# A change to a kernel

A Trainium2 kernel in raw Bass. Each change is traced through the code before it is run; then its result is given, and at the end why.

## The inputs

From the reference program:

~~~python
kernel_name = 'mk_xattn_ffn_d2_seqx_r8_b511b6'
~~~

The reference program's inputs, by name, type and shape:

~~~text
x: float32 [4, 256, 128]
ctx_1024: float32 [4, 512, 128]
mask_BxSxS2_bf1: bool [4, 256, 512]
mask_Bx1xSxS2_ik1: int32 [4, 1, 256, 512]
L0_xattn_Wq: float32 [128, 128]
L0_xattn_Wkv: float32 [128, 256]
L0_xattn_Wo: float32 [128, 128]
L0_ffn_W_r: float32 [128, 128]
L0_ffn_W_k: float32 [128, 128]
L0_ffn_W_v: float32 [128, 128]
L0_ffn_mu_r: float32 [128]
L0_ffn_mu_k: float32 [128]
L1_xattn_wQ_w: float32 [128, 128]
L1_xattn_wQ_b: float32 [128]
L1_xattn_wK_w: float32 [128, 128]
L1_xattn_wK_b: float32 [128]
L1_xattn_wV_w: float32 [128, 128]
L1_xattn_wV_b: float32 [128]
L1_xattn_wO_w: float32 [128, 128]
L1_xattn_wO_b: float32 [128]
L1_ffn_router_w: float32 [8, 128]
L1_ffn_gate_w: float32 [8, 352, 128]
L1_ffn_up_w: float32 [8, 352, 128]
L1_ffn_down_w: float32 [8, 128, 352]
~~~

## The kernel

This version passes the check below. Parts that the changes do not touch are left out, as marked.

~~~python
import concourse.bass as bass
from concourse import mybir
from contextlib import ExitStack
F32 = mybir.dt.float32
BF16 = mybir.dt.bfloat16
I32 = mybir.dt.int32
U32 = mybir.dt.uint32
ALU = mybir.AluOpType
ACT = mybir.ActivationFunctionType
AX_X = mybir.AxisListType.X
P = 128
B, SQ, SK, D = 4, 256, 512, 128
QT, KT = SQ // P, SK // P
TILES = B * QT
TOK = B * SQ
H0, D0 = 2, 64
H1, D1 = 16, 8
SPLIT = 3
ROWS = SPLIT * SPLIT * D1
GH = 4
GROUPS = H1 // GH
UNITS = B * GROUPS
MROWS = 2 * GH
R = MROWS + ROWS
E, I = 8, 352
ITILES = [(0, 128), (128, 128), (256, 96)]
HALF = P // 2
PHASE_BATCHES = (range(B // 2), range(B // 2, B))
PHASE_TOK = tuple(SQ * len(bs) for bs in PHASE_BATCHES)
PHASE_STEPS = tuple((E + (n - E) // HALF + 1) // 2 for n in PHASE_TOK)
PHASE_AT = (0, PHASE_STEPS[0])
STEPS = sum(PHASE_STEPS)
BIN_HALVES = tuple(n // HALF for n in PHASE_TOK)
BINS_ROWS = tuple(HALF * (E * n + 2 * k - n) for n, k in zip(BIN_HALVES, PHASE_STEPS))
EXPERT = 2 * I + 3 * D
STAGES = 7
STAGES_SOONER = 3
BIG = float(2 ** 32)
EPS = 1e-5
VW = D1 + 1
ROW = 2 * D + 1
NO_TOKEN = 1 << 20
YBUFS = 8
W_SIZES = [("Wq0", 128), ("Wk0", 128), ("Wv0", 128), ("Wo0", 256), ("Wr", 128), ("Wk", 128), ("Wv", 128),
           ("wQ", 128), ("wK", 128), ("wV", 128), ("wO", 128), ("router", E), ("mu_r", 1), ("mu_k", 1),
           ("bQ", 1), ("bK", 1), ("bV", 128), ("bO", 128)]
W_FIRST = 3 * 128
C_SIZES = [("ident", 128), ("tri", 128), ("rank8", 64), ("floor8", 64), ("thresholds", E * BIN_HALVES[0]), ("upto", 64), ("bins", QT * E),
           ("ids", TILES), ("row0", PHASE_STEPS[0]), ("slot_tile", 2 * PHASE_STEPS[0] * E)]
C_FIRST = 128
def columns(sizes):
    at, out = 0, {}
    for name, n in sizes:
        out[name] = (at, at + n)
        at += n
    return out, at
WCOL, WTOT = columns(W_SIZES)
CCOL, CTOT = columns(C_SIZES)
N0 = B * H0 * QT
SLOTS = N0 + 2
PLACE = {name: "A" for name in ("lnT", "q", "PV", "l2T", "rr", "vv", "l3T", "wO", "nT", "lg")}
PLACE |= {name: "M" for name in ("k0_", "wo", "kk", "fm", "oT", "pos", "Q")}
PLACE |= {name: "T" for name in ("v0_", "K", "V")}
MOVED = {}
AHEAD = 2
EARLY_AT = {"Q": 13, "parts": 13, "n0": -7, "q": -5, "k0_": -5, "PV": 5, "kk": 9, "wo": 6, "s2": 6, "n2": 7, "fm": 8, "n3": 12, "l2T": 8}
LATE_AT = {"k2": 9, "V": 4, "l3T": 12, "s0": -8, "rr": 9, "lnT": -6, "v0_": 2, "vv": 11, "s3": 11, "K": 3}
def beside0(offsets, extra):
    out = {u: list(extra.get(u, ())) for u in range(SLOTS)}
    for name, at in offsets.items():
        for b in range(AHEAD if at < 0 else 0, B):
            if 0 <= 4 * b + at < SLOTS:
                out[4 * b + at].append((name, b))
    return out
EARLY0 = beside0(EARLY_AT, {2: [("mix", 0)]})
LATE0 = beside0(LATE_AT, {5: [("c1k", 0)], 7: [("c1", 0)], 9: [("c1k", 1)], 10: [("c1", 1)], 13: [("c1k", 2), ("c1", 2)],
                          14: [("c1k", 3), ("c1", 3)]})
FIRST_Q = {15: (0, 4), 16: (4, 8), 17: (8, 12)}
LEAD = 6
BINS_FILLED_AT = {(2, 0): 0, (8, 0): 1}
BESIDE1 = {
    (0, 0): [("wo", 3)], (0, 1): [("s2", 3)], (0, 2): [("vv", 2)],
    (1, 0): [("s3", 2), ("n2", 3)], (1, 1): [("n3", 2)], (1, 2): [("l3T", 2)], (1, 3): [("l2T", 3)],
    (2, 1): [("Q", 2)], (2, 2): [("rr", 3)],
    (3, 0): [("parts", 2)], (3, 1): [("kk", 3)],
    (4, 0): [("k2", 3)], (4, 1): [("fm", 3)], (4, 2): [("vv", 3)],
    (5, 0): [("s3", 3)], (5, 1): [("oT", 0), ("n3", 3)], (5, 2): [("l3T", 3)], (5, 3): [("wO", 0)],
    (6, 0): [("s4", 0)], (6, 1): [("Q", 3)],
    (7, 0): [("n4", 0)], (7, 1): [("parts", 3)], (7, 2): [("nT", 0)], (7, 3): [("lg", 0)], (8, 0): [("hot", 0)], (8, 1): [("pos", 0)],
    (9, 1): [("oT", 1)], (9, 2): [("wO", 1)], (10, 0): [("s4", 1)], (11, 0): [("n4", 1)], (11, 2): [("nT", 1)],
    (11, 3): [("lg", 1)], (12, 0): [("hot", 1)], (12, 1): [("pos", 1)],
    (13, 1): [("oT", 2)], (13, 2): [("wO", 2)], (13, 3): [("s4", 2)], (14, 0): [("n4", 2)], (14, 2): [("nT", 2), ("tabA", 0), ("tabB", 0)],
    (14, 3): [("lg", 2)], (15, 0): [("hot", 2)], (15, 1): [("pos", 2)],
}
BESIDE2 = {(0, 0): [("oT", 3)], (0, 2): [("wO", 3), ("s4", 3)], (1, 0): [("n4", 3)], (1, 2): [("nT", 3)], (2, 0): [("lg", 3), ("hot", 3)],
           (2, 2): [("pos", 3)], (3, 0): [("tabA", 1)], (3, 2): [("tabB", 1)]}
ROWS_SOONER = PHASE_STEPS[0]
ROWS_IN_AT = {4: (8, 9), 5: (10,), 6: (11, 12), 7: (13,), 8: (14,), 9: (15,)}
def experts_parts():
    return [(s, part) for s in range(-2, STEPS + 1) for part in range(3)]
def phase_of(b):
    return b // len(PHASE_BATCHES[0])
def scores_at(u):
    return (u + 4, u + 5) if u % 2 == 0 and u + 4 < N0 else ()
def jobs_in_order():
    jobs = [("lnT0", "A"), ("k0_0", "M"), ("q0", "A")] + [(f"S{v}", f"S{v}") for v in range(4)]
    jobs += [("lnT1", "A"), ("k0_1", "M"), ("q1", "A")]
    for u in range(SLOTS):
        jobs += [(f"S{v}", f"S{v % 4}") for v in scores_at(u)]
        jobs += [(f"{n}{b}", PLACE[n]) for n, b in EARLY0[u] if n in PLACE]
        if u < N0:
            jobs.append((f"T{u}", f"T{u % 2}"))
        jobs += [(f"{n}{b}", PLACE[n].replace("T", f"T{(u + 1) % 2}")) for n, b in LATE0[u] if n in PLACE]
        jobs += [(f"QS{n}", f"S{n % 4}") for n in range(*FIRST_Q.get(u, (0, 0)))]
    jobs.append(("X0", "M"))
    for u in range(UNITS):
        for j in range(GH):
            if j == 1 and u >= 1:
                jobs.append((f"W{u - 1}", "A"))
            if j == 2 and u + 1 < UNITS:
                jobs.append((f"X{u + 1}", "M"))
            if j == 3 and u >= 1:
                jobs.append((f"O{u - 1}", "M"))
            jobs += [(f"{n}{b}", MOVED.get((n, b), PLACE[n])) for n, b in BESIDE1.get((u, j), []) if n in PLACE]
    jobs += [(f"W{UNITS - 1}", "A"), (f"O{UNITS - 1}", "M")]
    for at in experts_parts():
        jobs += [(f"{n}{b}", "M") for n, b in BESIDE2.get(at, []) if n in PLACE]
    return jobs
def placed(jobs):
    used, out = {}, {}
    for name, at in jobs:
        out[name] = (at, used.get(at, 0))
        used[at] = used.get(at, 0) + 1
    return out, used
JOBS, JOBS_AT = placed(jobs_in_order())
def norms_in_order():
    out = [("s0", 0), ("s0", 1)]
    for u in range(SLOTS):
        out += [n for n in EARLY0[u] + LATE0[u] if n[0] in ("s0", "s2", "s3")]
    for w in range(UNITS):
        for j in range(GH):
            out += [n for n in BESIDE1.get((w, j), []) if n[0] in ("s2", "s3", "s4")]
    return out + [n for at in experts_parts() for n in BESIDE2.get(at, []) if n[0] == "s4"]
NORM = {name: k + 1 for k, name in enumerate(norms_in_order())}
SCALED_BY_POOL = {("n3", 2), ("n2", 3), ("n3", 3), ("n4", 0), ("n4", 1), ("n4", 2)}
NORM_OF = {"n0": "s0", "n2": "s2", "n3": "s3", "n4": "s4"}
def build(nc, x_d, ctxT_d, m0_d, m1_d, m1k_d, w_d, moe_d, c_d, sel_d, out_d):
    scrK = nc.dram_tensor("k_parts_dram", (B, SPLIT, P, SK), BF16, kind="Internal").ap()
    scrQ = nc.dram_tensor("q_parts_dram", (B, SPLIT, P, SQ), BF16, kind="Internal").ap()
    bins_d = [nc.dram_tensor(f"binned{ph}_dram", (n, ROW), F32, kind="Internal").ap() for ph, n in enumerate(BINS_ROWS)]
    with ExitStack() as ctx:
        def sb(name, shape, dt=F32):
            return ctx.enter_context(nc.sbuf_tensor(name, shape, dt))[:]
        def sem(name):
            return ctx.enter_context(nc.semaphore(name))
        ps = ctx.enter_context(nc.psum_tensor("banks", [P, 8, 512], F32))[:]
        PLACES = {f"S{k}": ps[:, k, :] for k in range(4)} | {f"T{k}": ps[:, 4 + k, :] for k in range(2)}
        PLACES |= {"A": ps[:, 6, :], "M": ps[:, 7, :]}
        k_raw = sb("k_region", [P, 16384])
        q_raw = sb("q_region", [P, 8192])
        p_raw = sb("p_region", [P, 8192])
        c_raw = sb("ctx_region", [P, 2048])
        m0b = sb("mask0_bias", [P, TILES * SK], BF16)
        m1b = sb("mask1_bias", [P, TILES, SK], BF16)
        m1kb = sb("mask1_bias_by_key", [P, B * KT, SQ], BF16)
        v1 = sb("values1", [P, B * KT, H1, VW])
        junk = sb("scores_unused", [P, 2, SK], BF16)
        row = sb("token_rows", [P, TILES, ROW])
        lnT = sb("normed_T", [P, TOK])
        w = sb("weights", [P, WTOT])
        cst = sb("constants", [P, CTOT])
        identB = sb("ident_bf", [P, P], BF16)
        onesB = sb("ones_bf", [P, P], BF16)
        triB = sb("tri_bf", [P, P], BF16)
        binsB = sb("bins_bf", [P, QT * E], BF16)
        mixed = sb("mixed_weights", [P, 4, P])
        ln2T = sb("normed2_T", [P, SQ + 1])
        kact = sb("key_act", [P, SQ])
        gate = sb("gate", [P, QT, D])
        fq = sb("some_key", [P, 2, SQ])
        ln3T = sb("normed3_T", [P, SQ])
        q_rest = sb("q_split_rest", [P, SQ])
        q_parts = sb("q_split_parts", [P, SPLIT, SQ], BF16)
        stats = sb("ln_stats", [P, TILES, 6])
        mv = sb("ln_mean_var", [P, TILES, 2])
        rstd = sb("ln_rstd", [P, TILES])
        veps = sb("ln_var_eps", [P, TILES])
        mhalf = sb("minus_half", [P, TILES])
        omu = sb("one_minus_mu", [P, 2])
        mn0 = sb("min0", [P, N0])
        den0 = sb("sum0", [P, N0])
        rd0 = sb("inv_sum0", [P, N0])
        mx1 = sb("max1", [P, 2, QT, GH])
        nm1 = sb("neg_max1_parts", [P, 2, QT, 2, GH], BF16)
        rden = sb("inv_sum1", [P, 2, QT, GH])
        def W(name):
            return w[:, WCOL[name][0]:WCOL[name][1]]
        def C(name):
            return cst[:, CCOL[name][0]:CCOL[name][1]]
        def x(t):
            return row[:, t, D:2 * D]
        def ln(t):
            return row[:, t, 0:D]
        ident = C("ident")
        kst = k_raw.bitcast(BF16)
        qst = q_raw.bitcast(BF16)
        q0T = q_raw[:, 0:1024]
        m0u = q_raw[:, 1024:2048].bitcast(m0_d.dtype)
# ... lines 209 to 239 left out
        m1_in, m1k_in = sem("m1_in"), sem("m1k_in")
        full = {k: sem(f"place_full_{k}") for k in PLACES}
        free = {k: sem(f"place_free_{k}") for k in PLACES}
        const_bf, tri_set, ones_set, mix_done, row0_set = sem("const_bf"), sem("tri_set"), sem("ones_set"), sem("mix_done"), sem("row0_set")
        ln0_done, ln2_done, ln3_done, ln4_done = sem("ln0_done"), sem("ln2_done"), sem("ln3_done"), sem("ln4_done")
# ... lines 245 to 257 left out
        negmax1 = sem("negmax1")
# ... lines 259 to 271 left out
        def bank(job):
            return PLACES[JOBS[job][0]]
        def half(job):
            return bank(job)[:, 0:SQ]
        def claim(eng, job):
            k, before = JOBS[job]
            if before:
                eng.wait_ge(free[k], before)
        def arrived(eng, job):
            k, before = JOBS[job]
            eng.wait_ge(full[k], before + 1)
        def filled(ins, job):
            ins.then_inc(full[JOBS[job][0]], 1)
        def emptied(ins, job):
            ins.then_inc(free[JOBS[job][0]], 1)
        def copied(eng, job):
            k, before = JOBS[job]
            eng.wait_ge(free[k], before + 1)
        def pipeline(step, first=-2, end=STEPS + 1):
            for s in range(first, end):
                step(s, s % 2, lambda n: 0 <= n < STEPS)
        @block.sync
        def _(sp):
            def rows_of(b):
                return x_d.rearrange("(t p) c -> p t c", p=P)[:, QT * b:QT * (b + 1), :]
            def context(b):
                sp.dma_start(c_raw[:, b * SK:(b + 1) * SK], ctxT_d[:, b * SK:(b + 1) * SK]).then_inc(ctx_in[b], 16)
# ... lines 299 to 311 left out
            def keys_out(b):
                sp.wait_ge(k_split, b + 1)
                sp.dma_start(scrK[b].rearrange("i p n -> p i n"), k_parts[:, b % 2, :, :]).then_inc(k_wr, 16)
            def keys_back(b):
                sp.wait_ge(k_wr, 16 * (b + 1))
                sp.dma_start(k_raw[0:MROWS, b * 4096:(b + 1) * 4096].rearrange("p (u n) -> p u n", u=GROUPS),
                             sel_d[0:MROWS, :].unsqueeze(1).broadcast_to([MROWS, GROUPS, GH * SK // 2])).then_inc(k_in[b], 16)
                sp.dma_start(kst[MROWS:R, b * H1 * SK:(b + 1) * H1 * SK],
                             scrK[b].rearrange("i (d h) n -> (i d) (h n)", h=H1).unsqueeze(1)
                             .broadcast_to([SPLIT * D1, SPLIT, H1 * SK])).then_inc(k_in[b], 16)
            def queries_out(b):
                sp.dma_start(q_raw[0:MROWS, b * 2048:(b + 1) * 2048].rearrange("p (u n) -> p u n", u=2),
                             sel_d[MROWS:2 * MROWS, :].unsqueeze(1).broadcast_to([MROWS, 2, 1024])).then_inc(q_in[b], 16)
                sp.wait_ge(q_split, b + 1)
                sp.dma_start(scrQ[b].rearrange("j p n -> p j n"), q_parts).then_inc(q_wr, 16)
                sp.wait_ge(q_wr, 16 * (b + 1))
                for i in range(SPLIT):
                    at = MROWS + i * SPLIT * D1
                    sp.dma_start(qst[at:at + SPLIT * D1, b * H1 * SQ:(b + 1) * H1 * SQ],
                                 scrQ[b].rearrange("j (d h) n -> d j (h n)", h=H1)).then_inc(q_in[b], 16)
            keys_out(0)
# ... lines 333 to 353 left out
            def whose(ph, steps):
                lo = PHASE_STEPS[ph] + steps[0] - PHASE_AT[ph]
                _, r = nc.values_load_multi_w_load_instructions(experts[ph][:, lo:lo + len(steps)], engines=[sp.engine], min_val=0,
                                                                max_val=E - 1,
                                                                skip_runtime_bounds_check_because="the table is clamped to it")
                for k, s in enumerate(steps):
                    second[s] = r[k]
            def weights_in(s):
                if s >= STAGES:
                    sp.wait_ge(y_ready, s - STAGES + 1)
                sp.dma_start(stage[:, s % STAGES, :], moe_d[:, bass.ds(second[s] * EXPERT, EXPERT)]).then_inc(staged[s % STAGES], 16)
# ... lines 365 to 368 left out
            whose(0, range(STAGES_SOONER, PHASE_STEPS[0]))
            sp.wait_ge(st_ready, UNITS * GH)
            for s in range(STAGES_SOONER, PHASE_STEPS[0]):
                weights_in(s)
# ... lines 373 to 383 left out
            def inverse_root(what, b):
                pool.wait_ge(var_ready, NORM[what, b])
                ts = slice(QT * b, QT * (b + 1))
                g.tensor_tensor(rstd[:, ts], veps[:, ts], mhalf[:, ts], ALU.pow).then_inc(rstd_ready, 1)
                kind = {"s2": "n2", "s3": "n3", "s4": "n4"}.get(what)
                if (kind, b) in SCALED_BY_POOL:
                    pool.wait_ge(rstd_ready, NORM[what, b])
                    for t in range(QT * b, QT * (b + 1)):
                        last = g.tensor_scalar(ln(t), x(t), mv[:, t, 0:1], rstd[:, t:t + 1], ALU.subtract, ALU.mult)
                    last.then_inc({"n2": ln2_done, "n3": ln3_done, "n4": ln4_done}[kind], 1)
            def mask0(t):
                c = slice(t * SK, (t + 1) * SK)
                pool.wait_ge(m0_in[t // QT], 16)
                g.tensor_scalar(m0b[:, c], m0u[:, c], 1.0, -3.4e38, ALU.subtract, ALU.mult).then_inc(m0_conv, 1)
            def split_keys(b):
                f, p = k_rest, k_parts[:, b % 2]
                copied(pool, f"K{b}")
                if b >= 2:
                    pool.wait_ge(k_wr, 16 * (b - 1))
                g.tensor_copy(p[:, 0, :], f).then_inc(k_part, 1)
                pool.wait_ge(k_part, 3 * b + 1)
                g.tensor_tensor(f, f, p[:, 0, :], ALU.subtract).then_inc(k_part, 1)
                pool.wait_ge(k_part, 3 * b + 2)
                g.tensor_copy(p[:, 1, :], f).then_inc(k_part, 1)
                pool.wait_ge(k_part, 3 * b + 3)
                g.tensor_tensor(p[:, 2, :], f, p[:, 1, :], ALU.subtract).then_inc(k_split, 1)
            def output_bias(b):
                pool.wait_ge(w_in, 16)
                pool.wait_ge(ln3_done, b + 1)
                xs = row[:, QT * b:QT * (b + 1), D:2 * D]
                g.tensor_tensor(xs, xs, W("bO").unsqueeze(1).broadcast_to([P, QT, D]), ALU.add).then_inc(xb_done, 1)
# ... lines 415 to 454 left out
            def scatter(b):
                pool.wait_ge(ln4_done, b + 1)
                pool.wait_ge(slot_done, b + 1)
                pool.wait_ge(bins_blank[phase_of(b)], 16)
                for t in range(QT * b, QT * (b + 1)):
                    g.indirect_dma_start(bins_d[phase_of(b)], bass.IndirectOffsetOnAxis(ap=slot_u[:, t:t + 1], axis=0),
                                         row[:, t, :], None).then_inc(scattered, 16)
            def rows_in(s):
                ph = 0 if s < PHASE_AT[1] else 1
                pool.wait_ge(rows_done, 2 * (ph + 1))
                pool.wait_ge(scattered, 16 * QT * (PHASE_BATCHES[ph][-1] + 1))
                g.indirect_dma_start(gin[:, s, :], None, bins_d[ph], bass.IndirectOffsetOnAxis(ap=row_at[:, s:s + 1], axis=0))\
                    .then_inc(gin_in[s], 16)
# ... lines 468 to 493 left out
        def _(act):
            a = nc.scalar
            def masks_in(b):
                act.dma_start(m0u[:, b * QT * SK:(b + 1) * QT * SK], m0_d[:, b * QT * SK:(b + 1) * QT * SK]).then_inc(m0_in[b], 16)
            def tokens(b):
                return slice(b * SQ, (b + 1) * SQ)
            def beside(kind, b):
                job = f"{kind}{b}"
                if kind == "lnT":
                    arrived(act, job)
                    emptied(a.activation(lnT[:, tokens(b)], half(job), ACT.Copy), job)
                if kind == "q":
                    arrived(act, job)
                    emptied(a.activation(q0T[:, tokens(b)], half(job), ACT.Copy, scale=-float(D0) ** -0.5), job)
                if kind == "k0_":
                    arrived(act, job)
                    emptied(a.activation(k0T[:, b * SK:(b + 1) * SK], bank(job), ACT.Copy), job)
                if kind == "v0_":
                    arrived(act, job)
                    emptied(a.activation(v0[:, b * KT:(b + 1) * KT, :], bank(job).rearrange("p (t c) -> p t c", t=KT), ACT.Copy), job)
                if kind == "K":
                    arrived(act, job)
                    if b >= 1:
                        act.wait_ge(k_split, b)
                    emptied(a.activation(k_rest, bank(job), ACT.Identity, bias=W("bK")), job)
                if kind == "l2T":
                    arrived(act, job)
                    act.wait_ge(row0_set, 1)
                    emptied(a.activation(ln2T[:, 1:SQ + 1], half(job), ACT.Copy), job)
                if kind == "PV":
                    arrived(act, job)
                    emptied(a.activation(lnT[:, tokens(b)], half(job), ACT.Copy), job)
                if kind == "kk":
                    arrived(act, job)
                    if b >= 1:
                        arrived(act, f"vv{b - 1}")
                    emptied(a.activation(kact, half(job), ACT.Relu), job)
                if kind == "rr":
                    arrived(act, job)
                    emptied(a.activation(gate, half(job).rearrange("p (t c) -> p t c", t=QT), ACT.Tanh, scale=0.5), job)
                if kind == "l3T":
                    arrived(act, job)
                    emptied(a.activation(ln3T, half(job), ACT.Copy), job)
                if kind == "oT":
                    arrived(act, job)
                    emptied(a.activation(lnT[:, tokens(b)], half(job), ACT.Copy), job)
                if kind == "nT":
                    arrived(act, job)
                    emptied(a.activation(n3T[:, tokens(b)], half(job), ACT.Copy), job)
            for b in range(B):
                masks_in(b)
            def weights0(u):
                copied(act, f"S{u}")
                a.activation(pr0[:, u % 8, :], pr0[:, u % 8, :], ACT.Exp, bias=mn0[:, u:u + 1], scale=-1.0,
                             accum_out=den0[:, u:u + 1]).then_inc(exp0, 1)
            def weights0_by_key(u):
                b, q, h = u // 4, u // 2 % 2, u % 2
                arrived(act, f"T{u}")
                if b >= 2:
                    arrived(act, f"PV{b - 2}")
                emptied(a.activation(pt0[:, b % 2, h, :, q * P:(q + 1) * P], bank(f"T{u}").rearrange("p (t q) -> p t q", t=KT),
                                     ACT.Copy), f"T{u}")
# ... lines 556 to 567 left out
            def minus_max_rows(u):
                arrived(act, f"X{u}")
                src = half(f"X{u}")[:, 0:P].bitcast(BF16)[0:MROWS, :]
                dst = qst[0:MROWS, u * GH * SQ:(u + 1) * GH * SQ].rearrange("p (j q) -> p j q", j=GH)
                emptied(a.activation(dst, src.unsqueeze(1).broadcast_to([MROWS, GH, SQ]), ACT.Copy), f"X{u}")
            def copy_out(u):
                arrived(act, f"W{u}")
                if u >= 2:
                    arrived(act, f"O{u - 2}")
                emptied(a.activation(osb[:, u % 2, :], half(f"W{u}"), ACT.Copy), f"W{u}")
            def exps(u, j):
                n = 4 * u + j
                act.wait_ge(st_ready, n + 1)
                if j == 0 and u >= 2:
                    arrived(act, f"W{u - 2}")
                c = 2 * (j % 2)
                a.activation(pt[:, u % 2, j, :, :].rearrange("p (c t) q -> p c (t q)", c=2), ps[:, c:c + 2, :],
                             ACT.Exp, scale=float(D1) ** -0.5).then_inc(exp1, 1)
            minus_max_rows(0)
            for u in range(UNITS):
                for j in range(GH):
                    if j == 2 and u >= 1:
                        copy_out(u - 1)
                    if (u, j) in BINS_FILLED_AT:
# ... lines 592 to 595 left out
                    exps(u, j)
                    if j == 2 and u + 1 < UNITS:
                        minus_max_rows(u + 1)
                    for kind, b in BESIDE1.get((u, j), []):
                        beside(kind, b)
            def step(s, par, there):
                nxt = par ^ 1
                if there(s + 1):
                    act.wait_ge(gu_ready, s + 2)
                    if s >= 1:
                        act.wait_ge(h_done, s)
                    a.activation(eg[:, nxt, :], ps[:, 4 - 2 * nxt, 0:I], ACT.Tanh, scale=0.5).then_inc(eg_done, 1)
                if there(s + 2):
                    act.wait_ge(gT_ready, s + 3)
                    if s >= 0:
                        act.wait_ge(gu_ready, s + 1)
                    a.activation(ginT[:, par, :], ps[:, 0, 0:P], ACT.Copy).then_inc(gT_copied, 1)
                for kind, b in BESIDE2.get((s, 0), []):
                    beside(kind, b)
                if there(s):
# ... lines 616 to 618 left out
                    for n, (c, rows) in enumerate(ITILES):
                        last = a.activation(hT[0:rows, par, n * P:(n + 1) * P], ps[0:rows, 1, n * P:(n + 1) * P], ACT.Copy,
                                            scale=0.5)
                    last.then_inc(hT_copied, 1)
                for kind, b in BESIDE2.get((s, 1), []) + BESIDE2.get((s, 2), []):
                    beside(kind, b)
            pipeline(step, -2, 0)
            copy_out(UNITS - 1)
            pipeline(step, 0)
        @block.vector
        def _(dve):
            v = nc.vector
            steps = [0]
            def chain(ins):
                steps[0] += 1
                ins.then_inc(dve_step, 1)
                dve.wait_ge(dve_step, steps[0])
            def layer_stats(ts):
                for t in ts:
                    last = v.bn_stats(stats[:, t, :], x(t))
                chain(last)
                for t in ts:
                    last = v.bn_aggr(mv[:, t, :], stats[:, t, :])
                chain(last)
                return v.tensor_scalar(veps[:, ts[0]:ts[-1] + 1], mv[:, ts[0]:ts[-1] + 1, 1], EPS, None, ALU.add)
            def layer_scale(what, b, done):
                dve.wait_ge(rstd_ready, NORM[NORM_OF[what], b])
                for t in range(QT * b, QT * (b + 1)):
                    last = v.tensor_scalar(ln(t), x(t), mv[:, t, 0:1], rstd[:, t:t + 1], ALU.subtract, ALU.mult)
                last.then_inc(done, 1)
            def beside(kind, b):
# ... lines 650 to 667 left out
                if kind == "wo":
# ... lines 669 to 679 left out
                    copied(dve, job)
                if kind == "n2" and (kind, b) not in SCALED_BY_POOL:
                    layer_scale("n2", b, ln2_done)
                if kind == "k2":
# ... lines 684 to 694 left out
                if kind in ("s2", "s3", "s4"):
                    layer_stats(ts).then_inc(var_ready, 1)
                if kind == "n3" and (kind, b) not in SCALED_BY_POOL:
                    layer_scale("n3", b, ln3_done)
                if kind == "c1":
# ... lines 700 to 715 left out
                if kind == "parts":
# ... lines 717 to 721 left out
                    v.tensor_tensor(q_parts[:, 2, :], q_rest, q_parts[:, 1, :], ALU.subtract).then_inc(q_split, 1)
                if kind == "wO":
                    dve.wait_ge(xb_done, b + 1)
                    arrived(dve, job)
# ... lines 726 to 728 left out
                    copied(dve, job)
                if kind == "n4" and (kind, b) not in SCALED_BY_POOL:
                    layer_scale("n4", b, ln4_done)
                if kind == "hot":
# ... lines 733 to 739 left out
            def per_tile(c, b):
                return rt[:, c + QT * b:c + QT * (b + 1)]
            def alongside(ins):
                steps[0] += 1
                ins.then_inc(dve_step, 1)
            def one_hot(b):
                lgv = bank(f"lg{b}")[:, 0:QT * E].rearrange("p (t e) -> p t e", e=E)
                rank, floored = te(64, b), te(256, b)
                mxl, mxw = per_tile(384, b), per_tile(392, b)
                arrived(dve, f"lg{b}")
                chain(v.reduce_max(mxl, lgv, AX_X))
                for t in range(QT):
                    ins = v.scalar_tensor_tensor(rank[:, t, :], lgv[:, t, :], mxl[:, t:t + 1], C("rank8")[:, 0:E], ALU.is_equal, ALU.mult)
                emptied(ins, f"lg{b}")
                copied(dve, f"lg{b}")
                for t in range(QT):
                    ins = v.tensor_tensor_reduce(out=floored[:, t, :], in0=rank[:, t, :], in1=C("floor8")[:, 0:E], scale=1.0, scalar=0.0,
# ... lines 757 to 779 left out
            def table_ends(ph):
                n = BIN_HALVES[ph]
                upto = rt[:, 912:976].rearrange("p (e j) -> p e j", e=E)
                chain(v.reduce_sum(ntile, flags.rearrange("p (e j) -> p e j", e=E), AX_X))
                alongside(v.tensor_scalar(spare, ntile, -1.0, float(n), ALU.mult, ALU.add))
                chain(v.tensor_tensor(upto, ntile.unsqueeze(1).broadcast_to([P, E, E]), C("upto").rearrange("p (e j) -> p e j", e=E), ALU.mult))
                chain(v.reduce_sum(tend, upto, AX_X))
# ... lines 787 to 802 left out
            def masked_min(u):
                b, q = u // 4, u // 2 % 2
                t = QT * b + q
                arrived(dve, f"S{u}")
                if t >= QT:
                    dve.wait_ge(m0_conv, t - QT + 1)
                if u >= 8:
                    arrived(dve, f"T{u - 8}")
                ins = v.tensor_tensor_reduce(out=pr0[:, u % 8, :], in0=bank(f"S{u}"), in1=m0b[:, t * SK:(t + 1) * SK], scale=1.0,
                                             scalar=float("3e38"), op0=ALU.add, op1=ALU.min, accum_out=mn0[:, u:u + 1])
                emptied(ins, f"S{u}")
            def maximum(u, j, q, scores):
                return v.tensor_tensor_reduce(out=junk[:, q, :], in0=scores, in1=m1b[:, QT * (u // 4) + q, :],
                                              scale=1.0, scalar=-3e38, op0=ALU.add, op1=ALU.max,
                                              accum_out=mx1[:, u % 2, q, j:j + 1])
            def first_maximum(n):
                u, j, q = n // 8, n % 8 // 2, n % 2
                arrived(dve, f"QS{n}")
                dve.wait_ge(m1_conv, 1)
                if n >= 2:
                    copied(dve, f"QS{n - 2}")
                emptied(maximum(u, j, q, bank(f"QS{n}")), f"QS{n}")
                if n % 8 == 7:
                    for k in range(n - 3, n + 1):
                        copied(dve, f"QS{k}")
                    minus_maximum(u)
            def minus_maximum(u):
                par = u % 2
                if u >= 2:
                    arrived(dve, f"X{u - 2}")
                v.tensor_scalar(nm1[:, par, :, 0, :], mx1[:, par, :, :], -1.0, None, ALU.mult).then_inc(nm_hi, 1)
                dve.wait_ge(nm_hi, u + 1)
                v.scalar_tensor_tensor(nm1[:, par, :, 1, :], mx1[:, par, :, :], -1.0, nm1[:, par, :, 0, :],
                                       ALU.mult, ALU.subtract).then_inc(negmax1, 1)
            beside("s0", 0)
            dve.wait_ge(m0_in[0], 16)
            for t in range(QT):
                c = slice(t * SK, (t + 1) * SK)
                chain(v.tensor_scalar(m0b[:, c], m0u[:, c], 1.0, -3.4e38, ALU.subtract, ALU.mult))
            beside("n0", 0)
            beside("s0", 1)
            masked_min(0)
            beside("n0", 1)
            masked_min(1)
            dve.wait_ge(vones, 1)
            for u in range(SLOTS):
                if u + 2 < N0:
                    masked_min(u + 2)
                for kind, b in EARLY0[u] + LATE0[u]:
                    beside(kind, b)
                for n in range(*FIRST_Q.get(u, (0, 0))):
                    first_maximum(n)
            def maxima(h):
                u, j = h // GH, h % GH
                if u % 4 == 0:
                    dve.wait_ge(m1_conv, u // 4 + 1)
                for q in range(QT):
                    dve.wait_ge(sq_ready, 2 * (h - LEAD) + q + 1)
                    maximum(u, j, q, ps[:, 4 + q, :]).then_inc(sq_used, 1)
            def normalise(u):
                par, b, grp = u % 2, u // 4, u % 4
                arrived(dve, f"O{u}")
                src = half(f"O{u}").rearrange("p (q j c) -> p q j c", q=QT, j=GH)
                v.reciprocal(rden[:, par, :, :], src[:, :, :, D1]).then_inc(rd_done, 1)
                dve.wait_ge(rd_done, u + 1)
                dst = otok[:, QT * b:QT * (b + 1), grp * 32:(grp + 1) * 32].rearrange("p q (j d) -> p q j d", j=GH)
                emptied(v.tensor_tensor(dst, src[:, :, :, 0:D1], rden[:, par, :, :].unsqueeze(3).broadcast_to([P, QT, GH, D1]),
                                        ALU.mult), f"O{u}")
            copied(dve, f"QS{2 * LEAD - 2}")
            copied(dve, f"QS{2 * LEAD - 1}")
            for u in range(UNITS):
                for j in range(GH):
                    h = GH * u + j + LEAD
                    if h < GH * UNITS:
                        maxima(h)
                    if h % GH == GH - 1 and h < GH * UNITS:
                        dve.wait_ge(sq_used, 2 * (h - LEAD + 1))
                        minus_maximum(h // GH)
                    if j == 1 and u >= 2:
                        normalise(u - 2)
                    for kind, b in BESIDE1.get((u, j), []):
                        beside(kind, b)
            normalise(UNITS - 2)
            def step(s, par, there):
                nxt = par ^ 1
                for kind, b in BESIDE2.get((s, 0), []):
                    beside(kind, b)
                if there(s + 1):
                    dve.wait_ge(eg_done, s + 2)
                    v.scalar_tensor_tensor(eg[:, nxt, :], eg[:, nxt, :], 1.0, ps[:, 4 - 2 * nxt, 0:I], ALU.add, ALU.mult)\
                        .then_inc(silu_done, 1)
                    if s >= 1:
                        dve.wait_ge(hT_ready, s)
                    dve.wait_ge(silu_done, s + 2)
                    v.tensor_tensor(hh[:, nxt, :], ps[:, 5 - 2 * nxt, 0:I], eg[:, nxt, :], ALU.mult).then_inc(h_done, 1)
                for kind, b in BESIDE2.get((s, 1), []):
                    beside(kind, b)
                if there(s - 1):
                    dve.wait_ge(y_ready, s)
                    if s - 1 >= YBUFS:
                        dve.wait_ge(out_done[(s - 1) % YBUFS], 16 * ((s - 1) // YBUFS))
                    v.tensor_tensor(yo[:, (s - 1) % YBUFS, :], ps[:, 6, 0:P], gin[:, s - 1, D:2 * D], ALU.add).then_inc(y_copied, 1)
                for kind, b in BESIDE2.get((s, 2), []):
                    beside(kind, b)
            pipeline(step, -2, 0)
            normalise(UNITS - 1)
            pipeline(step, 0)
        @block.tensor
        def _(pe):
            m = nc.tensor
            def transposes(job, src, n):
                for t in range(n):
                    last = m.transpose(bank(job)[:, t * P:(t + 1) * P], src(t), ident)
                filled(last, job)
            def by_token(job, src, weight):
                for t in range(QT):
                    last = m.matmul(bank(job)[:, t * P:(t + 1) * P], src(t), W(weight), start=True, stop=True)
                filled(last, job)
            def at(b, t):
                return slice(b * SQ + t * P, b * SQ + (t + 1) * P)
            def context(b):
                pe.wait_ge(ctx_in[b], 16)
                return c_raw[:, b * SK:(b + 1) * SK]
            def values(job, b, weight):
                cx = context(b)
                for t in range(KT):
                    last = m.matmul(bank(job)[:, t * P:(t + 1) * P], cx[:, t * P:(t + 1) * P], W(weight), start=True, stop=True)
                filled(last, job)
            def beside(kind, b):
# ... lines 932 to 938 left out
                if kind == "q":
                    copied(pe, f"lnT{b}")
                    filled(m.matmul(half(job), W("Wq0"), lnT[:, b * SQ:(b + 1) * SQ], start=True, stop=True), job)
                if kind == "k0_":
                    filled(m.matmul(bank(job), W("Wk0"), context(b), start=True, stop=True), job)
# ... lines 944 to 960 left out
                if kind == "wo":
# ... lines 962 to 964 left out
                    filled(last, job)
                if kind == "l2T":
                    pe.wait_ge(ln2_done, b + 1)
                    transposes(job, lambda t: ln(QT * b + t), QT)
                if kind == "kk":
                    copied(pe, f"l2T{b}")
                    pe.wait_ge(mix_done, 4)
                    pe.wait_ge(row0_set, 1)
                    m.matmul(half(job), mixed[:, 0, :], ln2T[:, 1:SQ + 1], start=True, stop=False)
                    filled(m.matmul(half(job), mixed[:, 1, :], ln2T[:, 0:SQ], start=False, stop=True), job)
                if kind == "rr":
                    for t in range(QT):
# ... lines 977 to 995 left out
                if kind == "oT":
                    copied(pe, f"O{4 * b + 3}")
                    transposes(job, lambda t: otok[:, QT * b + t, :], QT)
                if kind == "wO":
                    copied(pe, f"oT{b}")
                    by_token(job, lambda t: lnT[:, at(b, t)], "wO")
                if kind == "nT":
                    pe.wait_ge(ln4_done, b + 1)
                    transposes(job, lambda t: ln(QT * b + t), QT)
                if kind == "lg":
                    copied(pe, f"nT{b}")
                    for t in range(QT):
# ... lines 1008 to 1028 left out
            def scores0(u):
                b, q, h = u // 4, u // 2 % 2, u % 2
                job = f"S{u}"
                claim(pe, job)
                copied(pe, f"q{b}")
                copied(pe, f"k0_{b}")
                r = slice(D0 * h, D0 * (h + 1))
                filled(m.matmul(bank(job), q0T[r, at(b, q)], k0T[r, b * SK:(b + 1) * SK], start=True, stop=True), job)
            def score_q(u, j, q, out):
                return m.matmul(out, qst[0:R, (u * GH + j) * SQ + q * P:(u * GH + j) * SQ + (q + 1) * P],
                                kst[0:R, (u * GH + j) * SK:(u * GH + j + 1) * SK], start=True, stop=True)
            def batch_in(b):
                pe.wait_ge(k_in[b], 32)
                pe.wait_ge(q_in[b], 64)
# ... lines 1043 to 1068 left out
            def scores_q(h, q):
                u, j = h // GH, h % GH
                if h >= GH * UNITS:
                    return
                if u % 4 == 0 and j == 0 and q == 0:
                    batch_in(u // 4)
                n = 2 * (h - LEAD) + q
                if n >= 2:
                    pe.wait_ge(sq_used, n - 1)
                else:
                    copied(pe, ("K", "V")[q] + str(B - 1))
                score_q(u, j, q, ps[:, 4 + q, :]).then_inc(sq_ready, 1)
            def scores_k(u, j, c):
                b, n = u // 4, 4 * u + j
                if j == 0 and c == 0:
                    copied(pe, f"X{u}")
                if u % 4 == 0 and j == 0 and c == 0:
                    pe.wait_ge(m1k_conv, b + 1)
                if n < 2:
                    copied(pe, f"QS{2 * LEAD - 4 + 2 * n + c}")
                elif c == 0:
                    pe.wait_ge(exp1, n - 1)
                out = ps[:, 2 * (j % 2) + c, :]
                m.matmul(out, identB, m1kb[:, b * KT + 2 * c:b * KT + 2 * c + 2, :].rearrange("p t q -> p (t q)"),
                         start=True, stop=False, skip_group_check=True)
                for t in range(2):
                    k = (u * GH + j) * SK + (2 * c + t) * P
                    last = m.matmul(out[:, t * SQ:(t + 1) * SQ], kst[0:R, k:k + P],
                                    qst[0:R, (u * GH + j) * SQ:(u * GH + j + 1) * SQ], start=False, stop=True, skip_group_check=True)
                if c == 1:
                    last.then_inc(st_ready, 1)
# ... lines 1100 to 1112 left out
            def turn_max(u):
                claim(pe, f"X{u}")
                pe.wait_ge(negmax1, u + 1)
                out = half(f"X{u}")[:, 0:P].bitcast(BF16)
                for q in range(QT):
                    last = m.transpose(out[0:MROWS, q * P:(q + 1) * P], nm1[:, u % 2, q, :, :].rearrange("p a j -> p (a j)"), identB)
                filled(last, f"X{u}")
            def turn_out(u):
                claim(pe, f"O{u}")
                copied(pe, f"W{u}")
                transposes(f"O{u}", lambda q: osb[:, u % 2, q * P:(q + 1) * P], QT)
            turn_max(0)
            for u in range(UNITS):
                for j in range(GH):
                    h = GH * u + j + LEAD
                    scores_q(h, 0)
                    scores_k(u, j, 0)
                    if j == 1 and u >= 1:
                        scores_k(u, j, 1)
                        scores_q(h, 1)
                        weigh(u - 1, 0)
                        weigh(u - 1, 1)
                    else:
                        scores_q(h, 1)
                        scores_k(u, j, 1)
                    if j == 2 and u + 1 < UNITS:
                        turn_max(u + 1)
                    if j == 3 and u >= 1:
                        turn_out(u - 1)
                    for kind, b in BESIDE1.get((u, j), []):
# ... lines 1143 to 1145 left out
            def load_expert(s):
                ph = s // PHASE_AT[1] if s < STEPS else 1
                ph = min(ph, 1)
                pe.wait_ge(experts_done, ph + 1)
                n = s - PHASE_AT[ph]
                _, r = nc.values_load_multi_w_load_instructions(experts[ph][:, n:n + 1], engines=[pe.engine], min_val=0, max_val=E - 1,
                                                                skip_runtime_bounds_check_because="the table is clamped to it")
                expert.append(r[0])
            def half_weights(s, r, c, n):
                if r == 0:
                    return moe_w[:, bass.ds(expert[s] * EXPERT + c, n)]
                return stage[:, s % STAGES, c:c + n]
            def step(s, par, there):
                nxt = par ^ 1
                if there(s + 1):
# ... lines 1161 to 1165 left out
                    for k in range(2):
                        first, second = (half_weights(s + 1, r, k * I, I) for r in range(2))
                        m.matmul(ps[0:HALF, 4 + k - 2 * nxt, 0:I], ginT[:, nxt, 0:HALF], first, start=True, stop=True)
                        last = m.matmul(ps[HALF:P, 4 + k - 2 * nxt, 0:I], ginT[:, nxt, HALF:P], second, start=True, stop=True)
                    last.then_inc(gu_ready, 1)
                if there(s + 2):
                    if s >= -1:
                        pe.wait_ge(gT_copied, s + 2)
                    pe.wait_ge(gin_in[s + 2], 16)
                    m.transpose(ps[:, 0, 0:P], gin[:, s + 2, 0:D], ident)\
                        .then_inc(gT_ready, 1)
                for kind, b in BESIDE2.get((s, 0), []):
                    beside(kind, b)
                if there(s):
# ... lines 1180 to 1182 left out
                    for n, (c, rows) in enumerate(ITILES):
                        last = m.transpose(ps[0:rows, 1, n * P:(n + 1) * P], hh[:, par, c:c + rows], ident)
                    last.then_inc(hT_ready, 1)
                for kind, b in BESIDE2.get((s, 1), []):
                    beside(kind, b)
                if there(s - 1):
# ... lines 1189 to 1191 left out
                    for n, (_, rows) in enumerate(ITILES):
                        first, second = (half_weights(s - 1, r, 2 * I + n * D, D) for r in range(2))
                        c = n * P + HALF
                        m.matmul(ps[0:HALF, 6, 0:P], hT[0:rows, nxt, c - HALF:c], first[0:rows], start=n == 0, stop=n == 2)
                        last = m.matmul(ps[HALF:P, 6, 0:P], hT[0:rows, nxt, c:c + HALF], second[0:rows], start=n == 0, stop=n == 2)
                    last.then_inc(y_ready, 1)
                for kind, b in BESIDE2.get((s, 2), []):
                    beside(kind, b)
            pe.wait_ge(exp1, UNITS * GH - 1)
            pipeline(step, -2, 0)
            weigh(UNITS - 1, 0)
            weigh(UNITS - 1, 1)
            turn_out(UNITS - 1)
            pipeline(step, 0)
def kernel(**inputs):
# ... lines 1207 to 1210 left out
    def by_dim(t):
        return t.reshape(t.shape[0], H1, D1).transpose(0, 2, 1).reshape(t.shape[0], D)
    def col(t):
        return t.reshape(D, 1)
# ... lines 1215 to 1218 left out
    packed = {
        "Wq0": a["L0_xattn_Wq"], "Wk0": kv[:, :D], "Wv0": kv[:, D:], "Wo0": by_head.reshape(D, H0 * D),
        "Wr": a["L0_ffn_W_r"].T, "Wk": a["L0_ffn_W_k"].T, "Wv": a["L0_ffn_W_v"].T,
        "wQ": by_dim(a["L1_xattn_wQ_w"].T), "wK": by_dim(a["L1_xattn_wK_w"].T), "wV": a["L1_xattn_wV_w"].T,
        "wO": a["L1_xattn_wO_w"].T, "router": a["L1_ffn_router_w"].T,
        "mu_r": col(a["L0_ffn_mu_r"]), "mu_k": col(a["L0_ffn_mu_k"]),
        "bQ": by_dim(a["L1_xattn_wQ_b"].reshape(1, D)).T, "bK": by_dim(a["L1_xattn_wK_b"].reshape(1, D)).T,
# ... lines 1226 to 1230 left out
    def put(name, value):
        const[:, CCOL[name][0]:CCOL[name][1]] = np.asarray(value, np.float32).reshape(-1, CCOL[name][1] - CCOL[name][0])
# ... lines 1233 to 1235 left out
    put("rank8", np.tile(E - e, TILES))
    put("floor8", np.tile(0.5 * (e == E - 1), TILES))
    put("thresholds", np.tile(HALF * np.arange(BIN_HALVES[0]), E))
    put("upto", e[None, :] <= e[:, None])
    put("bins", np.tile(PHASE_TOK[0] // P * e, QT))
# ... lines 1241 to 1247 left out
    def rows(t):
        return np.ascontiguousarray(t.reshape(TILES, P, SK).transpose(1, 0, 2)).reshape(P, TILES * SK)
# ... lines 1250 to 1252 left out
    for n, (at, size) in enumerate(ITILES):
        experts[0:size, :, 2 * I + n * D:2 * I + (n + 1) * D] = a["L1_ffn_down_w"][:, :, at:at + size].transpose(2, 0, 1)
    m1 = a["mask_Bx1xSxS2_ik1"].reshape(B, SQ, SK)
    by_key = m1.transpose(0, 2, 1)
    arrays = {
# ... lines 1258 to 1260 left out
        "mask1_dram": rows(m1).reshape(P, TILES, SK),
        "mask1k_dram": by_key.reshape(B * KT, P, SQ).transpose(1, 0, 2),
        "weights_dram": weights,
        "experts_dram": experts.reshape(D, E * EXPERT),
# ... lines 1265 to 1269 left out
    args = [nc.dram_tensor(k, t.shape, mybir.dt.from_np(t.dtype), kind="ExternalInput").ap() for k, t in arrays.items()]
    out = nc.dram_tensor("out_dram", (TOK, D), F32, kind="ExternalOutput").ap()
    build(nc, *args, out)
    r = run_bass_kernel_spmd(nc, [arrays], core_ids=[0])
    return r.results[0]["out_dram"].reshape(B, SQ, D)
~~~

## The check

Each version is built for the chip and then run in the instruction-level simulator with its race detector on. The run must end, and the outputs must be finite and agree with the reference within bounds. A version can fail by a data race, a semaphore race, a deadlock, NaN or inf, wrong values, a read of memory that it has not written, or a refusal by the build. The simulator fills memory that was never written with NaN and refuses most reads of bytes that still belong to an earlier tile.

## Change 1, to the kernel above

~~~diff
--- before.py
+++ after.py
@@ -116,13 +116,13 @@
     for u in range(UNITS):
         for j in range(GH):
             if j == 1 and u >= 1:
-                jobs.append((f"W{u - 1}", "A"))
+                jobs.append((f"W{u - 1}", "W"))
             if j == 2 and u + 1 < UNITS:
                 jobs.append((f"X{u + 1}", "M"))
             if j == 3 and u >= 1:
-                jobs.append((f"O{u - 1}", "M"))
+                jobs.append((f"O{u - 1}", "O"))
             jobs += [(f"{n}{b}", MOVED.get((n, b), PLACE[n])) for n, b in BESIDE1.get((u, j), []) if n in PLACE]
-    jobs += [(f"W{UNITS - 1}", "A"), (f"O{UNITS - 1}", "M")]
+    jobs += [(f"W{UNITS - 1}", "W"), (f"O{UNITS - 1}", "O")]
     for at in experts_parts():
         jobs += [(f"{n}{b}", "M") for n, b in BESIDE2.get(at, []) if n in PLACE]
     return jobs
@@ -155,7 +155,7 @@
             return ctx.enter_context(nc.semaphore(name))
         ps = ctx.enter_context(nc.psum_tensor("banks", [P, 8, 512], F32))[:]
         PLACES = {f"S{k}": ps[:, k, :] for k in range(4)} | {f"T{k}": ps[:, 4 + k, :] for k in range(2)}
-        PLACES |= {"A": ps[:, 6, :], "M": ps[:, 7, :]}
+        PLACES |= {"A": ps[:, 6, 0:SQ], "O": ps[:, 6, SQ:2 * SQ], "M": ps[:, 7, :], "W": ps[:, 7, SQ:2 * SQ]}
         k_raw = sb("k_region", [P, 16384])
         q_raw = sb("q_region", [P, 8192])
         p_raw = sb("p_region", [P, 8192])
~~~

### Trace

1. The diff, hunk by hunk.
- Hunk 1a: jobs `W{u-1}` move from place "A" to a new place "W"; touches `JOBS`, `full["W"]`, `free["W"]`, and the counts of A.
- Hunk 1b: jobs `O{u-1}` move from "M" to a new place "O"; touches `full["O"]`, `free["O"]`, and the counts of M.
- Hunk 1c: `W15` and `O15` follow to "W" and "O".
- Hunk 2: A shrinks to `ps[:, 6, 0:256]`, O is `ps[:, 6, 256:512]`, M stays `ps[:, 7, :]`, W is `ps[:, 7, 256:512]`.

2. Shapes and build. Do A's jobs fit 256 columns? `lnT`, `q`, `PV`, `l2T`, `rr`, `l3T`, `nT` are copied through `half(job)` or written by `transposes` with QT·P = 256 columns; `wO` writes 256, `lg` reads `0:QT * E` = 16. `half` on a 256-wide view is `[:, 0:SQ]`, in bounds. `O` takes 256 columns, `W` is read as `half`. Offset 256·4 = 1024 bytes is aligned, engines are unchanged. `full` and `free` are built over `PLACES`, so four semaphores are added. The writers of `vv`, `PV` and `weigh` are left out. Nothing printed is refused.

3. Counts. `placed` recounts per place: W{u} has before = u, O{u} has before = u. `copied(pe, f"W{u}")` waits `free["W"] >= u + 1`, raised by `copy_out`'s `emptied`. `claim(pe, "O{u}")` waits `free["O"] >= u`, raised by `normalise(u-1)`. `copied(pe, f"O{4 * b + 3}")` for `oT0` at (5,1) needs `free["O"] >= 4`; DVE runs `normalise(3)` at (5,1). Each of these semaphores has one incrementing engine.

4. Deadlock? Engine programs keep their order. Each claim now waits on the previous job of its own place, which the old chain had already emptied by then. Waits only loosen, so no new cycle.

5. Overlap of bytes in bank 7. Whole-bank M jobs: `k0_` writes `bank(job)`, 512 columns. With `"k0_": -5` and AHEAD = 2 the last is `k0_3` at slot 7, before `X0` and any W. In the unit loop `X` uses `half(...)[:, 0:P]`, `kk`, `oT` use `half`. `wo`, `Q`, `fm`, `pos` are partly left out. The printed M accesses of the loop stay below column 256, so bytes are disjoint from W.

6. Does disjoint suffice? The Trainium skill, "PSUM — Partial Sum Buffer", states that two different engines on one bank and quadrant at once collide, whether they touch the same bytes or disjoint columns. Ordering must therefore hold per bank.

7. Bank 7, W against X. u = 1: PE does `weigh(0, ·)` at j = 1 (W0, bank 7 upper), then at j = 2 `scores_q`, `scores_k`, `turn_max(2)`, which transposes into `out[0:MROWS, ...]` of bank 7, quadrant 0. ACT at j = 2 runs `copy_out(0)`, reading W0 from bank 7 on all partitions, then `exps(1, 2)`.
Does PE's write of X2 wait for that read? `turn_max` has `claim(pe, "X2")`, `free["M"]`: the previous M job is now X1 (after `wo3`; `vv2`, `l3T2` are A). ACT emptied X1 at (0,2), long before. `pe.wait_ge(negmax1, 3)` comes from DVE at h = 11, unit 1, j = 1. `scores_k(1, 2, 0)` has n = 6 and waits `exp1 >= 5`, that is `exps(1, 0)`, two ACT instructions before `copy_out(0)`. No wait reaches `free["W"] >= 1` until `turn_out(0)` at j = 3, after X2. In the old code W0 lay in bank 6. The PE write and ACT read of bank 7 are unordered.

8. Middle and last trips. u = 8: `copy_out(7)` against `turn_max(9)`; the PE wait is `exp1 >= 33`, `exps(8, 0)`; `pos0` at (8,1) adds a further M user of bank 7 next to W7. u = 14: `copy_out(13)` against `turn_max(15)`, the same gap. u = 15 has no X. The pair recurs 14 times.

9. Bank 6, O against A. `turn_out(0)` at (1,3) writes columns 256:512; PE next runs `l2T3` at (1,3), transposing into columns 0:256, claimed on `free["A"]` only. ACT then reads `l2T3`, while DVE's `normalise(0)` reads O0 at (2,1). `Q2` at (2,1) is M; `rr3` at (2,2) writes A in bank 6; its inputs do not visibly wait on `free["O"]`. Also `turn_out(0)` no longer waits for ACT's read of `l3T2` at (1,2): `claim` has before = 0, and `copied(pe, "W0")` covers `copy_out(0)`, which precedes that read. A second unordered pair.

10. Expert phase. `y` uses `ps[:, 6, 0:P]` while `O15` now shares bank 6; the waits at lines 1189 to 1191 are left out. This comes later anyway.

11. Weighing. Build, counts and liveness hold on the printed lines. The first fault is the unordered cross-engine use of one bank in unit 1: X2 against W0 in bank 7, then O0 against `l3T2` in bank 6. Both lack an ordering on every schedule. The bytes are disjoint, so a purely byte-level detector could let it pass; bank conflicts count as races, so the forecast is a PSUM bank conflict.

Verdict before the run: it fails with a data race (chance of passing: 10 in 100).

### Result

The version failed with a data race.

~~~text
PsumBankConflict: PSUM bank conflict (core 0): PE WRITE(banks) and the earlier Activation READ(banks) both use PSUM bank 7, partitions 0-31, and nothing orders them: the earlier instruction is Activation instruction #80 and engine PE is only synchronized with Activation instructions through #78.
Prior Instruction I-753 : ACT Activation wait:S[place_full_W]>=1 out=[dt.float32@ctx_region_set+1024:[[2048, 128], [1, 256]]] in=[dt.float32@banks_set+3840:[[4096, 128], [1, 256]], 0, 1, 0] func=ActivationFunctionType.Copy  update:S[place_free_W]++1
Current Instruction I-2762 :  PE Matmult wait:S[negmax1]>=3 out=[dt.bfloat16@banks_set+7168:[[8192, 8], [1, 128]]] in=[dt.bfloat16@ident_bf_set:[[128, 128], [1, 128]], dt.bfloat16@neg_max1_parts_set:[[32, 128], [1, 8]]] start_tensor_calc=True stop_tensor_calc=True is_transpose=True tile_size=(128, 32) tile_position=(0, 0) 
~~~

## Why change 1 failed

Another version passed the same check. Against the failing version:

~~~diff
--- before.py
+++ after.py
@@ -61,7 +61,7 @@
 PLACE = {name: "A" for name in ("lnT", "q", "PV", "l2T", "rr", "vv", "l3T", "wO", "nT", "lg")}
 PLACE |= {name: "M" for name in ("k0_", "wo", "kk", "fm", "oT", "pos", "Q")}
 PLACE |= {name: "T" for name in ("v0_", "K", "V")}
-MOVED = {}
+MOVED = {("l2T", 3): "M", ("wO", 0): "M", ("lg", 0): "M", ("lg", 1): "M", ("lg", 2): "M"}
 AHEAD = 2
 EARLY_AT = {"Q": 13, "parts": 13, "n0": -7, "q": -5, "k0_": -5, "PV": 5, "kk": 9, "wo": 6, "s2": 6, "n2": 7, "fm": 8, "n3": 12, "l2T": 8}
 LATE_AT = {"k2": 9, "V": 4, "l3T": 12, "s0": -8, "rr": 9, "lnT": -6, "v0_": 2, "vv": 11, "s3": 11, "K": 3}
@@ -116,13 +116,13 @@
     for u in range(UNITS):
         for j in range(GH):
             if j == 1 and u >= 1:
-                jobs.append((f"W{u - 1}", "W"))
+                jobs.append((f"W{u - 1}", "A"))
             if j == 2 and u + 1 < UNITS:
                 jobs.append((f"X{u + 1}", "M"))
             if j == 3 and u >= 1:
-                jobs.append((f"O{u - 1}", "O"))
+                jobs.append((f"O{u - 1}", "A"))
             jobs += [(f"{n}{b}", MOVED.get((n, b), PLACE[n])) for n, b in BESIDE1.get((u, j), []) if n in PLACE]
-    jobs += [(f"W{UNITS - 1}", "W"), (f"O{UNITS - 1}", "O")]
+    jobs += [(f"W{UNITS - 1}", "A"), (f"O{UNITS - 1}", "A")]
     for at in experts_parts():
         jobs += [(f"{n}{b}", "M") for n, b in BESIDE2.get(at, []) if n in PLACE]
     return jobs
@@ -155,7 +155,7 @@
             return ctx.enter_context(nc.semaphore(name))
         ps = ctx.enter_context(nc.psum_tensor("banks", [P, 8, 512], F32))[:]
         PLACES = {f"S{k}": ps[:, k, :] for k in range(4)} | {f"T{k}": ps[:, 4 + k, :] for k in range(2)}
-        PLACES |= {"A": ps[:, 6, 0:SQ], "O": ps[:, 6, SQ:2 * SQ], "M": ps[:, 7, :], "W": ps[:, 7, SQ:2 * SQ]}
+        PLACES |= {"A": ps[:, 6, :], "M": ps[:, 7, :]}
         k_raw = sb("k_region", [P, 16384])
         q_raw = sb("q_region", [P, 8192])
         p_raw = sb("p_region", [P, 8192])
@@ -878,7 +878,7 @@
                     if h % GH == GH - 1 and h < GH * UNITS:
                         dve.wait_ge(sq_used, 2 * (h - LEAD + 1))
                         minus_maximum(h // GH)
-                    if j == 1 and u >= 2:
+                    if j == 0 and u >= 2:
                         normalise(u - 2)
                     for kind, b in BESIDE1.get((u, j), []):
                         beside(kind, b)
~~~

The change lays `"W": ps[:, 7, SQ:2 * SQ]` inside bank 7, which `"M"` also holds, each with its own `free` semaphore. The deciding rule is in the Trainium skill, "PSUM — Partial Sum Buffer": two engines on one bank and quadrant collide even on disjoint columns. The message enforces the same rule.

I-753 is `copy_out(0)`, reading W0 at 7·512 + 256 = 3840 on 128 partitions. I-2762 is the first transpose of `turn_max(2)`, at bf16 offset 7·1024 = 7168 on 8 partitions, waiting for `negmax1` ≥ 3. Its `claim` waits only for X1 to be emptied. `scores_k(1, 2, 0)` waits for `exp1` ≥ 5, which is `exps(1, 0)`. `exps(1, 1)` and `copy_out(0)` follow on Activation, which fits #78 and #80. `copied(pe, f"W{u}")` comes only in `turn_out(0)`, after X2.

The same `turn_max` and `copy_out` stand in the passing kernel, where W lay in bank 6 and X in bank 7. The repair returns W to `"A"` and restores `{"A": ps[:, 6, :], "M": ps[:, 7, :]}`, one semaphore chain per bank, which is a cure. O joins that chain, so `claim` orders O0 behind the read of `l3T2`, and the second fault is absent.

By that skill page, a chip raises `PSUM_COLLISION` and the copy can read wrong data when the two overlap in time (not run).

The trace in hindsight. The forecast was right. Steps 6 and 7 decided it: X2 against W0 in bank 7, with `exps(1, 0)` two Activation instructions before `copy_out(0)`, fitting #78 and #80.

Step 9 is false in "no longer waits for ACT's read of `l3T2`". It never waited: O0 lay in bank 7 and its claim covered X2, which Activation empties before that read. The bank 6 pair itself stands in the code (not run).

The result settles step 11's doubt: disjoint bytes in one bank are reported. Steps 2 and 5 rested partly on left-out writers (`weigh`, `vv`, `PV`, `wo`, `Q`, `fm`, `pos`), step 8's count of 14 on left-out waits around `pos`, and step 10 on left-out waits.

To carry over. When a change splits a PSUM bank into column halves with separate semaphores, list every job in that bank. Check that each TensorE write is ordered against each other engine's read in the same quadrant, whether or not the columns overlap.
